# A change to a kernel

A Trainium2 kernel in Tile. Each change is traced through the code before it is run; then its result is given, and at the end why.

## The inputs

From the reference program:

~~~python
kernel_name = 'mk_conv_preact_d2_conv_nchw384_25aa02'
def setup_inputs(seed: int = 0):
    np.random.seed(seed)
    _w = jnp.asarray
    def _rec_inputs():
        import jax
        import jax.numpy as jnp
        _gk = jax.random.key(seed)
        x = -0.0001538 + 1 * jax.random.normal(jax.random.fold_in(_gk, 1), (4, 384, 64, 64), jnp.float32)
        return x
    x = _rec_inputs()
    def _L0_conv_setup():
        import jax, jax.numpy as jnp
        import numpy as np
        DIM = 384
        D_STATE = 16
        D_CONV = 4
        EXPAND = 2
        D_INNER = EXPAND * DIM
        DT_RANK = DIM // 16
        B_SZ, H_SP, W_SP = (4, 64, 64)
        def _silu(v):
            return v * jax.nn.sigmoid(v)
        key = jax.random.key(seed)
        ks = jax.random.split(key, 12)
        s = lambda k, shape, scale: jax.random.normal(k, shape, dtype=jnp.float32) * scale
        x = jax.random.normal(ks[0], (B_SZ, DIM, H_SP, W_SP), dtype=jnp.float32)
        inputs = {'x': x, 'ln_w': jnp.ones((DIM,), jnp.float32), 'ln_b': jnp.zeros((DIM,), jnp.float32), 'in_proj_w': s(ks[1], (2 * D_INNER, DIM), DIM ** (-0.5)), 'conv_w': s(ks[2], (D_INNER, 1, D_CONV), D_CONV ** (-0.5)), 'conv_b': s(ks[3], (D_INNER,), 0.02), 'x_proj_w': s(ks[4], (DT_RANK + 2 * D_STATE, D_INNER), D_INNER ** (-0.5)), 'dt_w': s(ks[5], (D_INNER, DT_RANK), DT_RANK ** (-0.5)), 'dt_b': s(ks[6], (D_INNER,), 0.5) - 4.0, 'A_log': jnp.log(jnp.broadcast_to(jnp.arange(1, D_STATE + 1, dtype=jnp.float32), (D_INNER, D_STATE))), 'D': jnp.ones((D_INNER,), jnp.float32), 'out_proj_w': s(ks[7], (DIM, D_INNER), D_INNER ** (-0.5))}
        return inputs
    _L0_conv_all = _L0_conv_setup()
    _L0_conv_in = {k: v for k, v in _L0_conv_all.items() if k in ('ln_w', 'ln_b', 'in_proj_w', 'conv_w', 'conv_b', 'x_proj_w', 'dt_w', 'dt_b', 'A_log', 'D', 'out_proj_w', )}
    del _L0_conv_all
    def _L1_conv_setup():
        import jax, jax.numpy as jnp
        import numpy as np
        K, P, S, HEADS = (3, 1, 2, 12)
        key = jax.random.key(seed)
        ks = jax.random.split(key, 6)
        B, C, H, W = (8, 384, 64, 64)
        k4h = K ** 4 * HEADS
        return {'x': jax.random.normal(ks[0], (B, C, H, W), jnp.float32), 'attn_w': jax.random.normal(ks[1], (k4h, C), jnp.float32) * 0.02, 'attn_b': jnp.zeros((k4h,), jnp.float32), 'conv_w': jax.random.normal(ks[2], (K * K * C, C), jnp.float32) * np.sqrt(2.0 / (K * K * C)), 'proj_w': jax.random.normal(ks[3], (C, C), jnp.float32) * 0.02, 'proj_b': jnp.zeros((C,), jnp.float32)}
    _L1_conv_all = _L1_conv_setup()
    _L1_conv_in = {k: v for k, v in _L1_conv_all.items() if k in ('attn_w', 'attn_b', 'conv_w', 'proj_w', 'proj_b', )}
    del _L1_conv_all
    return {
        "x": x,
        "L0_conv_ln_w": _L0_conv_in["ln_w"],
        "L0_conv_ln_b": _L0_conv_in["ln_b"],
        "L0_conv_in_proj_w": _L0_conv_in["in_proj_w"],
        "L0_conv_conv_w": _L0_conv_in["conv_w"],
        "L0_conv_conv_b": _L0_conv_in["conv_b"],
        "L0_conv_x_proj_w": _L0_conv_in["x_proj_w"],
        "L0_conv_dt_w": _L0_conv_in["dt_w"],
        "L0_conv_dt_b": _L0_conv_in["dt_b"],
        "L0_conv_A_log": _L0_conv_in["A_log"],
        "L0_conv_D": _L0_conv_in["D"],
        "L0_conv_out_proj_w": _L0_conv_in["out_proj_w"],
        "L1_conv_attn_w": _L1_conv_in["attn_w"],
        "L1_conv_attn_b": _L1_conv_in["attn_b"],
        "L1_conv_conv_w": _L1_conv_in["conv_w"],
        "L1_conv_proj_w": _L1_conv_in["proj_w"],
        "L1_conv_proj_b": _L1_conv_in["proj_b"],
    }
~~~

## The kernel

This version passes the check below. Parts that the changes do not touch are left out, as marked.

~~~python
from contextlib import ExitStack
import concourse.bass as bass
import concourse.tile as tile
from concourse import mybir
from concourse._compat import with_exitstack
F32 = mybir.dt.float32
AF = mybir.ActivationFunctionType
ALU = mybir.AluOpType
AX = mybir.AxisListType
P = 128
C = 384
NCB = C // P
DI = 768
NJ = DI // P
NS = 16
RK = 24
KC = 4
TM = 241
CG = 32
NQ = DI // CG
NG = NS // 4
HEADS = 12
HD = C // HEADS
KK = 9
GW = 11
EXP_LN = "natural_log_exp_and_others"
class InOrder:
    def __init__(self, tc, engine):
        self.tc = tc
        self.engine = engine
    def __getattr__(self, name):
        issue = getattr(self.engine, name)
        def call(*args, **kwargs):
            return self.tc.keep_in_program_order(issue(*args, **kwargs))
        return call
def group_norm_coeffs(pe, ve, ae, gp, small, psum, blk12, mhalf, st, sc, bi):
    mv = small.tile([P, NCB, 2], F32, tag="mv", name="mv")
    neg = small.tile([P, 1], F32, tag="mg", name="neg")
    dev = small.tile([P, NCB], F32, tag="dev", name="dev")
    for cb in range(NCB):
        ve.bn_aggr(mv[:, cb, :], st[cb])
    yield False
    ps = psum.tile([P, 2, TM], F32, tag="mm", name="pm")
    for cb in range(NCB):
        pe.matmul(ps[:, 0, 0:1], blk12, mv[:, cb, 0:1], start=(cb == 0), stop=(cb == NCB - 1))
    yield True
    ae.mul(neg, ps[:, 0, 0:1], -1.0)
    ae.activation(dev, mv[:, :, 0], AF.Square, bias=neg)
    yield False
    ps = psum.tile([P, 2, TM], F32, tag="mm", name="pv")
    for cb in range(NCB):
        pe.matmul(ps[:, 0, 0:1], blk12, mv[:, cb, 1:2], start=(cb == 0), stop=False)
    for cb in range(NCB):
        pe.matmul(ps[:, 0, 0:1], blk12, dev[:, cb : cb + 1], start=False, stop=(cb == NCB - 1))
    yield True
    ve.tensor_scalar_add(sc, ps[:, 0, 0:1], 1e-5)
    gp.tensor_tensor(sc, sc, mhalf[:, 0:1], ALU.pow)
    yield False
    ae.mul(bi, neg, sc)
@with_exitstack
def mamba_layer(ctx, tc, x, w, x1, sc1, bi1, consts, behind):
    nc = tc.nc
    B, _, L = x.shape
    blk12, ident, eps, one = consts
    pe, ve, ae, gp, sp = (
        InOrder(tc, e) for e in (nc.tensor, nc.vector, nc.scalar, nc.gpsimd, nc.sync)
    )
    wp = ctx.enter_context(tc.tile_pool(name="wp", bufs=1))
    small = ctx.enter_context(tc.tile_pool(name="small", bufs=2))
    io = ctx.enter_context(tc.tile_pool(name="io", bufs=2))
    fronts = ExitStack()
    wf = fronts.enter_context(tc.tile_pool(name="wf", bufs=1, side="right"))
    iof = fronts.enter_context(tc.tile_pool(name="iof", bufs=3, side="right"))
    front = fronts.enter_context(tc.tile_pool(name="front", bufs=1, side="right"))
    cross = ctx.enter_context(tc.tile_pool(name="cross", bufs=2))
    rep = ctx.enter_context(tc.tile_pool(name="rep", bufs=3))
    scan = ctx.enter_context(tc.tile_pool(name="scan", bufs=5))
    dram = ctx.enter_context(tc.tile_pool(name="dscr", bufs=3, space=bass.MemoryType.DRAM))
    pmm = ctx.enter_context(tc.tile_pool(name="pmm", bufs=2, space=bass.MemoryType.PSUM))
    pbb = ctx.enter_context(tc.tile_pool(name="pbb", bufs=1, space=bass.MemoryType.PSUM))
    pda = ctx.enter_context(tc.tile_pool(name="pda", bufs=1, space=bass.MemoryType.PSUM))
    py = ctx.enter_context(tc.tile_pool(name="py", bufs=1, space=bass.MemoryType.PSUM))
    def load(name, shape, pool=wp):
        t = pool.tile(shape, F32, tag=name, name=name)
        sp.dma_start(t, w[name])
        return t
    mhalf = wp.tile([P, 2], F32, tag="mhalf", name="mhalf")
    gp.memset(mhalf, -0.5)
    XT = 256
    XS = 512
    NX = L // XS
    coeffs = {}
    xstats = {}
    def x_load(b, i):
        n, cb = divmod(i, NCB)
        if i == 0:
            xstats[b] = small.tile([P, NCB, NX, 6], F32, tag="xst", name="xst", bufs=1)
        xs = iof.tile([P, NCB, XT], F32, tag="xt", name="xs").rearrange("p cb l -> p (cb l)")[:, :XS]
        sp.dma_start(xs, x[b, :, n * XS : (n + 1) * XS].rearrange("(p cb) l -> p cb l", cb=NCB)[:, cb])
        return xs
    def x_stat(b, i, xs):
        n, cb = divmod(i, NCB)
        ve.bn_stats(xstats[b][:, cb, n, :], xs)
    norms = []
    def x_coeffs(b):
        st = [xstats[b][:, cb].rearrange("p a s -> p (a s)") for cb in range(NCB)]
        sc = small.tile([P, 1], F32, tag="sc0", name="sc0")
        bi = small.tile([P, 1], F32, tag="bi0", name="bi0")
        avs = small.tile([P, P], F32, tag="avs", name="avs")
        bc = small.tile([P, 1], F32, tag="bc0", name="bc0")
        def parts():
            yield from group_norm_coeffs(pe, ve, ae, gp, small, pmm, blk12, mhalf, st, sc, bi)
            ae.mul(avs, avg, sc)
            yield False
            pb = pmm.tile([P, 2, TM], F32, tag="mm", name="pb")
            pe.matmul(pb[:, 0, 0:1], avg, bi, start=True, stop=True)
            yield True
            ve.scalar_tensor_tensor(bc, pb[:, 0, 0:1], -float(NCB), bi, ALU.mult, ALU.add)
        norms.append([parts(), False])
        coeffs[b] = (sc, avs, bc)
    def norm_part(reads):
        if norms and norms[0][1] == reads:
            norms[0][1] = next(norms[0][0], None)
            if norms[0][1] is None:
                norms.pop(0)
    avg = load("avg", [P, P], wf)
# ... lines 127 to 131 left out
    win = wf.tile([P, NCB, 2 * DI], F32, tag="win", name="win")
# ... lines 133 to 136 left out
    KX = 2 * NS + RK + 1
    xd = wf.tile([2 * CG, 1 + TM], F32, tag="xd", name="xd")
    gp.memset(xd, 1.0)
    wdt = wf.tile([KX, DI], F32, tag="wdt", name="wdt")
    sp.dma_start(wdt[2 * NS :, :], w["wdt"])
    alog = load("alog", [P, NQ, NG])
    sel = load("sel", [2 * NS, NG // 2, P], wf)
    cdiag = wf.tile([P, NJ, KC, P], F32, tag="cdiag", name="cdiag")
    ddiag = wp.tile([P, NJ, P], F32, tag="ddiag", name="ddiag")
    def w_taps(j0, j1):
        for j in range(j0, j1):
            for k in range(KC):
                gp.tensor_scalar(cdiag[:, j, k, :], ident, cw[:, j, k : k + 1], None, ALU.mult)
    pw = py.tile([P, TM], F32, tag="y", name="pw")
    bxz = wf.tile([P, 2 * NJ], F32, tag="bxz", name="bxz")
    cws = wf.tile([P, NJ], F32, tag="cws", name="cws")
    pad = wf.tile([P, NJ], F32, tag="pad", name="pad")
    def w_bias(j0, j1):
        for j in range(j0, j1):
            for cb in range(NCB):
                pe.matmul(
                    pw[:, j : j + 1],
                    win[:, cb, j * P : (j + 1) * P],
                    lnb[:, cb : cb + 1],
                    start=(cb == 0),
                    stop=(cb == NCB - 1),
                )
    def w_scale(half):
        js = slice(NJ * half, NJ * (half + 1))
        ve.tensor_copy(bxz[:, js], pw[:, js])
        for cb in range(NCB):
            part = win[:, cb, DI * half : DI * (half + 1)]
            ve.tensor_scalar(part, part, lnw[:, cb : cb + 1], None, ALU.mult)
    ae.preload_act_table_set(EXP_LN)
    aneg = wp.tile([P, NQ, NG], F32, tag="aneg", name="aneg")
    assert L == -(-L // TM) * TM - 1
    chunks = [(b, ci, t0, min(TM, L - t0)) for b in range(B) for ci, t0 in enumerate(range(0, L, TM))]
    NC = -(-L // TM)
    NU = NQ // 2
# ... lines 176 to 179 left out
    def f_load(c):
        c.xt = iof.tile([P, NCB, XT], F32, tag="xt", name="xt")
        sp.dma_start(
            c.xt[:, :, : c.n], x[c.b, :, c.t0 : c.t0 + c.n].rearrange("(p cb) l -> p cb l", cb=NCB)
        )
        if c.n < TM:
            gp.memset(c.xt[:, :, c.n : TM], 0.0)
    def f_mean(c):
        t = c.t
        c.sc, avs, c.bias = coeffs[c.b]
        c.ps = pmm.tile([P, 2, TM], F32, tag="mm", name="ps_ln")
        for cb in range(NCB):
            pe.matmul(c.ps[:, 0, :t], avs, c.xt[:, cb, :t], start=(cb == 0), stop=(cb == NCB - 1))
    def f_center(c, u=None):
        t = c.t
        c.u = front.tile([P, NCB, TM], F32, tag="u", name="u", bufs=2) if u is None else u
        ve.scalar_tensor_tensor(
            c.u[:, :, :t],
            c.xt[:, :, :t],
            c.sc,
            c.ps[:, 0:1, :t].to_broadcast([P, NCB, t]),
            ALU.mult,
            ALU.subtract,
        )
    def f_square(c):
        t, u = c.t, c.u
        c.sq = front.tile([P, NCB, TM], F32, tag="sq", name="sq")
        ae.activation(c.sq[:, :, :t], u[:, :, :t], AF.Square, bias=c.bias)
    def f_var(c):
        half = (c.t + 1) // 2
        c.spans = [(0, half), (c.t - half, half)]
        pv = pmm.tile([P, 2, TM], F32, tag="mm", name="ps_var")
        for i, (k0, n) in enumerate(c.spans):
            for cb in range(NCB):
                pe.matmul(
                    pv[:n, i, 0:1], c.sq[:, cb, k0 : k0 + n], onesc, start=(cb == 0), stop=(cb == NCB - 1)
                )
        c.pv = pv
    def f_root(c):
        n = c.spans[0][1]
        c.vs = front.tile([P, 2], F32, tag="vs", name="vs")
        ve.tensor_scalar_add(c.vs[:n, :], c.pv[:n, :, 0], 1e-5)
    def f_pow(c):
        n = c.spans[0][1]
        gp.tensor_tensor(c.vs[:n, :], c.vs[:n, :], mhalf[:n, :], ALU.pow)
    def f_rs(c):
        c.ps = pmm.tile([P, 2, TM], F32, tag="mm", name="ps_rs")
        for i, (k0, n) in enumerate(c.spans):
            pe.matmul(
                c.ps[:, 0, k0 : k0 + n],
                c.vs[:n, i : i + 1].to_broadcast([n, P]),
                ident[:n, :n],
                start=True,
                stop=True,
            )
    def f_scale(c):
        t, u = c.t, c.u
        ve.scalar_tensor_tensor(
            u[:, :, :t],
            u[:, :, :t],
            c.bias,
            c.ps[:, 0:1, :t].to_broadcast([P, NCB, t]),
            ALU.add,
            ALU.mult,
        )
    def project(c, jj):
        t = c.t
        pp = pmm.tile([P, 2, TM], F32, tag="mm", name="ps_in")
# ... lines 248 to 257 left out
    def f_x(c, jj):
        t = c.t
        if jj == 0:
            c.xb = front.tile([P, NJ, KC - 1 + TM], F32, tag="xb", name="xb")
# ... lines 262 to 267 left out
        if jj == NJ // 2 - 1 and c.t0 + c.n < L:
            halo[c.b] = small.tile([P, NJ, KC - 1], F32, tag="halo", name="halo")
            ae.copy(halo[c.b], c.xb[:, :, t : t + KC - 1])
    def f_conv(c, jj):
        t = c.t
        if jj == 0:
            c.xc = cross.tile([P, NJ, 1 + TM], F32, tag="xc", name="xc", bufs=3)
        pp = pmm.tile([P, 2, TM], F32, tag="mm", name="ps_cv")
# ... lines 276 to 281 left out
        for h in range(2):
            j = 2 * jj + h
            ae.activation(c.xc[:, j, 1:], pp[:, h, :t], AF.Identity, bias=cbias[:, j : j + 1])
    def f_z(c, jj):
        if jj == 0:
            c.zs = cross.tile([P, NJ, 1 + TM], F32, tag="zs", name="zs", bufs=3)
        pp = project(c, NJ // 2 + jj)
        for h in range(2):
            j = 2 * jj + h
            ae.activation(
                c.zs[:, j, 1:], pp[:, h, : c.t], AF.Identity, bias=bxz[:, NJ + j : NJ + j + 1]
            )
    def silu(c, name):
        g = getattr(c, name)
        ae.activation(g[:, :, 1:], g[:, :, 1:], AF.Silu)
        if c.ci == 0:
            gp.memset(g[:, :, 0:1], 0.0)
    def f_silu(c, *names):
        for name in names:
            silu(c, name)
        ae.preload_act_table_set(EXP_LN)
        if c.ci > 0:
            for name in names:
                ae.copy(getattr(c, name)[:, :, 0:1], getattr(c.last, name)[:, :, TM:])
    def f_bc(c):
        t = c.t
        px = pmm.tile([P, 2, TM], F32, tag="mm", name="ps_xd")
        for j in range(NJ):
            pe.matmul(
                px[: 2 * NS + RK, 0, :t], wx[:, j, :], c.xc[:, j, 1:], start=(j == 0), stop=(j == NJ - 1)
            )
        c.px = px
    def f_xd(c):
        t, px = c.t, c.px
        ae.copy(xd[: 2 * NS, 0:1], xd[: 2 * NS, TM:])
        ae.copy(xd[: 2 * NS + RK, 1:], px[: 2 * NS + RK, 0, :t])
        bcd = dram.tile([2, NG, 4, TM], F32, tag="bcd", name="bcd")
        for k in range(2):
            sp.dma_start(bcd[k].rearrange("g r t -> (g r) t"), xd[NS * k : NS * (k + 1), 1 - k : 1 - k + TM])
        c.bcd = bcd
    def f_dt(c, jj):
        t = c.t
        if jj == 0:
            c.dt = front.tile([P, NJ, TM], F32, tag="dt", name="dt")
        pp = pmm.tile([P, 2, TM], F32, tag="mm", name="ps_dt")
        for h in range(2):
            j = 2 * jj + h
            pe.matmul(
                pp[:, h, :t], wdt[2 * NS :, j * P : (j + 1) * P], xd[2 * NS : KX, 1:], start=True, stop=True
            )
        ae.activation(c.dt[:, 2 * jj : 2 * jj + 2, :t], pp[:, :, :t], AF.Exp)
    def f_store(v, name):
        d = dram.tile([NJ, CG, 4, TM], F32, tag=name, name=name)
        for q in range(4):
            sp.dma_start(d[:, :, q, :].rearrange("j c t -> c j t"), v[CG * q : CG * (q + 1)])
        return d
    def f_log(c):
        t = c.t
        ae.activation(c.dt[:, :, :t], c.dt[:, :, :t], AF.Ln, bias=one)
        c.dtd = f_store(c.dt, "dtd")
    def f_spread(c):
        t = c.t
        c.bc = []
        for k in range(2):
            m = cross.tile([P, 15 * k + NG * TM], F32, tag=f"bc{k}", name=f"bc{k}")[:, 15 * k :]
            m = m.rearrange("p (g t) -> p g t", g=NG)
            for r in range(4):
                sp.dma_start(
                    m[CG * r : CG * (r + 1)], c.bcd[k, :, r, :].unsqueeze(0).to_broadcast([CG, NG, TM])
                )
            c.bc.append(m)
    def f_b(c):
        for g in range(ND):
            pe.matmul(bp[:, g, : c.t], sel[:, g, :], xd[: 2 * NS, 1:], start=True, stop=True)
    def f_plog(c, jj):
        c.pl = pmm.tile([P, 2, TM], F32, tag="mm", name="ps_lg")
        ae.activation(c.pl, c.dt[:, 2 * jj : 2 * jj + 2, :], AF.Ln, bias=one)
    def f_dtx(c, jj):
        if jj == 0:
            c.dtx = front.tile([P, NJ, TM], F32, tag="dtx", name="dtx")
        ve.tensor_mul(c.dtx[:, 2 * jj : 2 * jj + 2, :], c.pl, c.xc[:, 2 * jj : 2 * jj + 2, 1:])
        if jj == NJ // 2 - 1:
            c.dxd = f_store(c.dtx, "dxd")
    EARLY, READY, SCAN, POOL, MID, LATE = range(6)
    def at(f, *args):
        def part(c):
            f(c, *args)
        part.f = f
        return part
    plan = {
# ... lines 372 to 388 left out
        (12, LATE): [at(f_conv, 2)],
        (13, POOL): [at(f_silu, "xc", "zs")],
        (14, POOL): [f_bc],
        (15, EARLY): [f_xd],
# ... lines 393 to 411 left out
    def chunk(k):
        if k not in live:
            c = live[k] = Chunk()
            c.b, c.ci, c.t0, c.n = chunks[k]
            c.t, c.last = TM, live.get(k - 1)
        return live[k]
    def catch_up(s, when):
        for r, w in sorted(plan):
            n = 6 * r + w
            if 0 <= n < 6 * 20 and ((n - 40) * 23 // 41 if n < 81 else 23 + (n - 81) * 22 // 36) == 6 * s + when:
                for part in plan[r, w]:
                    f = getattr(part, "f", None)
                    if f is f_silu:
                        silu(first, "zs")
                    if f is not f_x:
                        part(second)
    def parts(s, when):
        if s < 0:
            if s == -1 and when == POOL:
                for jj in range(NJ // 2):
                    f_x(second, jj)
            return
        for k in range(s // NU + 3, s // NU - 4, -1):
            if 0 <= k < len(chunks):
                r = s - NU * (k - 2)
                if k == 1 and r < 20:
                    catch_up(s, when)
                    continue
                for part in plan.get((r, when), []) + ends.get((r - 3 * NU, when), []):
                    part(chunk(k))
    das = [pda.tile([P, 1024], F32, tag=f"da{i}", name=f"da{i}") for i in range(2)]
    for da in das:
        ve.memset(da[:, : NG * (1 + TM)].rearrange("p (g s) -> p g s", g=NG)[:, :, 0:1], 0.0)
    bp = pbb.tile([P, 2, TM], F32, tag="bp", name="bp")
    ND = NG // 2
    units = {}
    states = {}
    class Unit:
        def __init__(self, n):
            k, m = divmod(n, NU)
            self.c = live[k]
            self.t = self.c.t
            self.seg = 1 + self.t
            self.j, h = divmod(m, 2)
            self.i0 = 2 * h
            self.q0 = 4 * self.j + self.i0
            self.first = h == 0
    def unit(n):
        if not 0 <= n < NU * len(chunks):
            return None
        if n not in units:
            units[n] = Unit(n)
        return units[n]
    def s_fetch(n):
        u, u2 = unit(n), unit(n + 1)
        c, t = u.c, u.t
        u.dtr = u2.dtr = rep.tile([P, 4, TM], F32, tag="dtr", name="dtr")
        dxr = rep.tile([P, 2, 496], F32, tag="dxr", name="dxr")[:, :, : 2 * TM]
        for m, d in ((dxr, c.dxd), (u.dtr.rearrange("p (a i) t -> p a (i t)", a=2), c.dtd)):
            for r in range(4):
                sp.dma_start(m[CG * r : CG * (r + 1)], d[u.j].rearrange("c (a i) t -> c a (i t)", a=2))
        dxr = dxr.rearrange("p a (i t) -> p a i t", i=2)
        u.dxr, u2.dxr = dxr[:, 0], dxr[:, 1]
    def s_inputs(u):
        c, t = u.c, u.t
        if c.t0 == 0 and u.q0 == 0:
            states[c.b] = small.tile([P, NQ, NG], F32, tag="st", name="st")
            ve.memset(states[c.b], 0.0)
        u.st = states[c.b]
        u.h = scan.tile([P, 2 * NG * (1 + TM)], F32, tag="h", name="h")
        u.h4 = u.h[:, : 2 * NG * u.seg].rearrange("p (k g s) -> p k g s", k=2, g=NG)
        gp.tensor_mul(
            u.h4[:, :, ND:, 1:],
            u.dxr[:, :, :t].unsqueeze(2).to_broadcast([P, 2, NG - ND, t]),
            c.bc[0][:, ND:, :t].unsqueeze(1).to_broadcast([P, 2, NG - ND, t]),
        )
    def s_inputs2(u):
        t = u.t
        ve.tensor_mul(
            u.h4[:, :, :ND, 1:],
            u.dxr[:, :, :t].unsqueeze(2).to_broadcast([P, 2, ND, t]),
            bp[:, :, :t].unsqueeze(1).to_broadcast([P, 2, ND, t]),
        )
    def s_decay(u, k):
        da, seg = das[k], u.seg
        for g in range(NG):
            ae.activation(
                da[:, g * seg + 1 : (g + 1) * seg],
                u.dtr[:, u.i0 + k, : u.t],
                AF.Exp,
                scale=aneg[:, u.q0 + k, g : g + 1],
            )
    def s_scan(u, k):
        hk = u.h[:, k * NG * u.seg : (k + 1) * NG * u.seg]
        ve.tensor_tensor_scan(hk, das[k][:, : NG * u.seg], hk, 0.0, ALU.mult, ALU.add)
    def s_carry(u):
        ae.copy(u.h4[:, :, :, 0:1], u.st[:, u.q0 : u.q0 + 2, :].unsqueeze(3))
    def s_save(u):
        ae.copy(u.st[:, u.q0 : u.q0 + 2, :].unsqueeze(3), u.h4[:, :, :, TM:])
    def s_outputs(u):
        gp.tensor_mul(
            u.h4[:, :, :, :TM], u.h4[:, :, :, :TM], u.c.bc[1].unsqueeze(1).to_broadcast([P, 2, NG, TM])
        )
    def s_sum(u, u2):
        c, t = u.c, u.t
        y = py.tile([P, TM], F32, tag="y", name="y")
        pe.matmul(y[:, :t], ddiag[:, u.j, :], c.xc[:, u.j, :TM], start=True, stop=False, skip_group_check=True)
        for g in range(NG):
            for i in range(4):
                h4 = (u, u2)[i // 2].h4
                pe.matmul(
                    y[CG * i : CG * (i + 1), :t],
                    ssum,
                    h4[:, i % 2, g, :TM],
                    start=False,
                    stop=(g == NG - 1),
                    skip_group_check=True,
                )
        u2.y = y
    def s_gate(u):
        c, t = u.c, u.t
        ve.tensor_mul(c.zs[:, u.j, :t], u.y[:, :t], c.zs[:, u.j, :t])
    st1 = {}
    def e_tokens(c, v):
        return v[c.b, :, c.t0 - 1 + c.lo : c.t0 - 1 + TM].rearrange("(p cb) l -> p cb l", cb=NCB)
    def e_load(c):
        c.lo = 1 if c.ci == 0 else 0
        c.xr = io.tile([P, NCB, XT], F32, tag="xr", name="xr")
        sp.dma_start(c.xr[:, :, c.lo : TM], e_tokens(c, x))
    def e_project(c, cb):
        lo = c.lo
        po = pmm.tile([P, 2, TM], F32, tag="mm", name="ps_out")
        pe.matmul(po[:, 0, lo:], ident, c.xr[:, cb, lo:TM], start=True, stop=False)
        for j in range(NJ):
            pe.matmul(po[:, 0, lo:], wout[:, j, cb, :], c.zs[:, j, lo:TM], start=False, stop=(j == NJ - 1))
        ae.copy(c.xr[:, cb, lo:TM], po[:, 0, lo:])
    def e_store(c):
        if c.ci == 0:
            st1[c.b] = small.tile([P, NCB, NC, 6], F32, tag="st1", name="st1")
        for cb in range(NCB):
            ve.bn_stats(st1[c.b][:, cb, c.ci, :], c.xr[:, cb, c.lo : TM])
        sp.dma_start(e_tokens(c, x1), c.xr[:, :, c.lo : TM])
        if c.ci == NC - 1:
            b = c.b
            st = [st1[b][:, cb].rearrange("p a s -> p (a s)") for cb in range(NCB)]
            made = group_norm_coeffs(
                pe, ve, ae, gp, small, pmm, blk12, mhalf, st, sc1[:, b : b + 1], bi1[:, b : b + 1]
            )
            norms.append([made, False])
    first, second, third = chunk(0), chunk(1), chunk(2)
    f_load(first)
    f_load(second)
    f_load(third)
    sp.dma_start(win[:, :, DI:], w["win"][:, :, DI:])
    ssum = load("ssum", [P, CG])
    dvec = load("dvec", [P, NJ])
# ... lines 568 to 603 left out
    f_center(third, io.tile([P, NCB, XT], F32, tag="xr", name="u"))
# ... lines 605 to 626 left out
    for j in range(NJ):
        gp.tensor_scalar(ddiag[:, j, :], ident, dvec[:, j : j + 1], None, ALU.mult)
    for jj in range(NJ // 2):
        f_z(first, jj)
    pending = []
    front_end = NU * (len(chunks) - 1) - 1
    for s in range(-4, NU * (len(chunks) + 2)):
        k, m = divmod(s, NU)
        if m % 2 == 0 and unit(s + 4) is not None:
            s_fetch(s + 4)
        parts(s, EARLY)
        if m % 4 == 3 or s >= NU * len(chunks):
            norm_part(False)
        if (u := unit(s + 1)) is not None:
            s_inputs2(u)
        if (u := unit(s - 3)) is not None and not u.first:
            s_gate(u)
        parts(s, READY)
        b, ci = chunks[k][:2] if 0 <= k < len(chunks) else (B, 0)
        if b + 1 < B:
            n, e = divmod(NU * ci + m - 3, NU // 2)
            if e == 0 and 0 < n <= NCB * NX:
                x_stat(b + 1, n - 1, pending.pop())
            if e == 1 and 0 <= n < NCB * NX:
                pending.append(x_load(b + 1, n))
            if e == 2 and n == NCB * NX:
                x_coeffs(b + 1)
        for i in range(2):
            if (u := unit(s)) is not None:
                s_scan(u, i)
            if i == 1:
                parts(s, SCAN)
            if (u := unit(s + 1)) is not None:
                if i == 0:
                    s_carry(u)
                s_decay(u, i)
            if i == 0 and (u := unit(s - 1)) is not None:
                s_save(u)
        if (u := unit(s - 1)) is not None:
            s_outputs(u)
        norm_part(True)
        parts(s, POOL)
        if (u := unit(s + 2)) is not None:
            s_inputs(u)
        if (u := unit(s - 2)) is not None and not u.first:
            s_sum(unit(s - 3), u)
        parts(s, MID)
        parts(s, LATE)
        if s == front_end:
            fronts.close()
        if s >= front_end:
            over = das[0] if s >= NU * len(chunks) - 1 else None
            behind(lambda: pmm.tile([P, 2, TM], F32, tag="mm", name="psv").rearrange("p a b -> p (a b)"), over)
NR = 4
ROWS = 2 * NR + 1
class OutlookTile:
    def __init__(self, i, H, W):
        self.NW = W // 2
        NT = H // (2 * NR)
        self.i, self.W = i, W
        self.b, self.t = divmod(i, NT)
        self.first, self.last = self.t == 0, self.t == NT - 1
        self.lo = 1 if self.first else 0
        self.vin, self.ain, self.bd = {}, {}, {}
    def load(self, sp, x1, xr):
        c, W = self, self.W
        for cb in range(NCB):
            sp.dma_start(
                xr[:, cb, c.lo :, :],
                x1[c.b, :, (2 * NR * c.t + c.lo - 1) * W : (2 * NR * c.t + ROWS - 1) * W].rearrange(
                    "(p cb) (r w) -> p cb r w", cb=NCB, w=W
                )[:, cb],
            )
        self.xr = xr
    def pixels(self, gp, ae, xp, sc1, bi1):
        c, W, b = self, self.W, self.b
        gp.memset(xp[:, 0, :, :, 0:1], 0.0)
        if c.first:
            gp.memset(xp[:, :, :, 0, :], 0.0)
        for kj in range(3):
            j0 = 1 if kj == 0 else 0
            w0 = 2 * j0 + kj - 1
            for odd in range(2):
                r0 = 1 if odd else 2 * c.lo
                i0 = NR + 1 if odd else c.lo
                i1 = ROWS if odd else NR + 1
                ae.activation(
                    xp[:, kj, :, i0:i1, j0:],
                    c.xr[:, :, r0:ROWS:2, w0 : W - 2 + kj : 2],
                    AF.Identity,
                    bias=bi1[:, b : b + 1],
                    scale=sc1[:, b : b + 1],
                )
            yield
        c.xf = xp.rearrange("p kj cb r w -> p kj cb (r w)")
    def pixel(self, q):
        ki, kj = divmod(q, 3)
        row = (0, NR + 1, 1)[ki]
        return self.xf[:, kj, :, row * self.NW : (row + NR) * self.NW]
    def pool(self, ve, t2, t3):
        self.t2 = t2
        ve.tensor_add(t2, self.pixel(4), self.pixel(5))
        ve.tensor_add(t3, self.pixel(7), self.pixel(8))
        ve.tensor_add(t2, t2, t3)
    def weights(self, pe, ve, ae, sp, psa, pool, wa, ab, ad):
        HO = HEADS * KK
        NH = HO * KK // 2
        for h in range(2):
            for cb in range(NCB):
# ... lines 736 to 741 left out
                )
        yield
        at = pool.tile([P, 2 * NH], F32, tag="at", name="at")
        ve.scalar_tensor_tensor(
# ... lines 746 to 753 left out
        mx = pool.tile([P, HO], F32, tag="mx", name="mx")
        ve.reduce_max(mx, at.rearrange("p (q a) -> p a q", q=KK), AX.X)
        ve.tensor_sub(qs, qs, mx.unsqueeze(1).to_broadcast([P, KK, HO]))
        yield
        ae.activation(at, at, AF.Exp, scale=float(HD) ** -0.5)
        rs = pool.tile([P, HO], F32, tag="rs", name="rs1")
# ... lines 760 to 762 left out
        sp.dma_start(ad[: P * KK, :].rearrange("(p q) a -> p (q a)", q=KK), at)
    def values(self, pe, wv, q, ps):
        pix = self.pixel(q)
        for cb in range(NCB):
            pe.matmul(ps, pix[:, cb, :], wv[:, cb, q, :], start=(cb == 0), stop=(cb == NCB - 1))
@with_exitstack
def outlook_layer(ctx, tc, x1, w, out, sc1, bi1, weights, ready):
    nc = tc.nc
    B, _, H, W = out.shape
    NW = W // 2
    NT = H // (2 * NR)
    HO = HEADS * KK
    NGW = 3
    VQ = 3
    pe, ve, ae, gp, sp = (
        InOrder(tc, e) for e in (nc.tensor, nc.vector, nc.scalar, nc.gpsimd, nc.sync)
    )
    wa, ab, wv, wpr, pb, own, vds, ads = (
        weights[name] for name in ("wa", "ab", "wv", "wpr", "pb", "own", "vds", "ads")
    )
    io = ctx.enter_context(tc.tile_pool(name="io1", bufs=3))
    act = ctx.enter_context(tc.tile_pool(name="act1", bufs=2))
    pa = ctx.enter_context(tc.tile_pool(name="pa", bufs=1, space=bass.MemoryType.PSUM))
    pv = ctx.enter_context(tc.tile_pool(name="pv", bufs=3, space=bass.MemoryType.PSUM))
    pt = ctx.enter_context(tc.tile_pool(name="pt", bufs=1, space=bass.MemoryType.PSUM))
    tiles = ready + [OutlookTile(i, H, W) for i in range(len(ready), B * NT)]
    def p_load(c):
        c.load(sp, x1, io.tile([P, NCB, ROWS, W], F32, tag="xr", name="xr"))
    def p_pixels(c):
        xp = act.tile([P, 3, NCB, ROWS, NW], F32, tag="xp", name="xp")
        for _ in c.pixels(gp, ae, xp, sc1, bi1):
            pass
        t2 = act.tile([P, NCB, NR * NW], F32, tag="t2", name="t2")
        t3 = act.tile([P, NCB, NR * NW], F32, tag="t3", name="t3", bufs=1)
        c.pool(ve, t2, t3)
    def p_weights(c):
        psa = pa.tile([P, 2, 512], F32, tag="psa", name="psa")
        c.made = c.weights(pe, ve, ae, sp, psa, act, wa, ab, ads[c.i % 2])
        next(c.made)
        next(c.made)
    def p_values(c, q):
        if q % VQ == 0:
            c.vst = act.tile([P, VQ, C], F32, tag="vst", name="vst", bufs=3)
        psv = pv.tile([P, 512], F32, tag="pv", name="psv")
        c.values(pe, wv, q, psv[:, :C])
        ae.copy(c.vst[:, q % VQ, :], psv[:, :C])
        if q % VQ == VQ - 1:
            sp.dma_start(
                vds[c.i % 2][: P * KK, :].rearrange("(p q) c -> p q c", q=KK)[:, q - VQ + 1 : q + 1, :], c.vst
            )
    def fetch(c, r, name, width, src):
        n = GW * KK
        dst = act.tile([n, NGW, width], F32, tag=name, name=name, bufs=3)
        for g in range(NGW):
            row = (r * NW + g * GW) * KK
            sp.dma_start(dst[:, g, :], src[row : row + n, :])
        return dst
    def p_fetch_weights(c, r):
        c.ain[r] = fetch(c, r, "ain", HO, ads[c.i % 2])
    def p_fetch_values(c, r):
        c.vin[r] = fetch(c, r, "vin", C, vds[c.i % 2])
    def p_blocks(c, r, part, parts):
        n = GW * KK
        if part == 0:
            c.bd[r] = act.tile([n, NGW, GW, HO], F32, tag="bd", name="bd")
# ... lines 828 to 831 left out
        elif part == 0:
            for g in range(NGW):
                gp.tensor_mul(
                    bd[:, g],
                    c.ain[r][:, g : g + 1, :].to_broadcast([n, GW, HO]),
                    own.unsqueeze(2).to_broadcast([n, GW, HO]),
                )
    def p_attend(c, r):
        c.ps = ps = pt.tile([P, NCB, 512], F32, tag="ps", name="ps")
        for g in range(NGW):
            nw = min(GW, NW - g * GW)
            n = nw * KK
            for hg in range(NCB):
                for i in range(4):
                    k = 4 * hg + i
                    pe.matmul(
                        ps[HD * i : HD * (i + 1), hg, g * GW * KK : g * GW * KK + n],
                        c.vin[r][:n, g, k * HD : (k + 1) * HD],
                        c.bd[r][:n, g, :nw, k * KK : (k + 1) * KK],
                        start=True,
                        stop=True,
                    )
    def p_fold(c, r):
        if r == 0:
            c.fold = fold = act.tile([P, NCB, ROWS, W + 2], F32, tag="fold", name="fold")
            if c.first:
                gp.memset(fold, 0.0)
            else:
                gp.memset(fold[:, :, 1:, :], 0.0)
                gp.tensor_copy(fold[:, :, 0, :], tiles[c.i - 1].fold[:, :, ROWS - 1, :])
        for hg in range(NCB):
            src = c.ps[:, hg, : NW * KK].rearrange("p (w ki kj) -> p ki w kj", ki=3, kj=3)
            dst = c.fold[:, hg, 2 * r : 2 * r + 3, 0:W].rearrange("p ki (w kj) -> p ki w kj", kj=2)
            ve.tensor_add(dst, dst, src[:, :, :, 0:2])
            dst = c.fold[:, hg, 2 * r : 2 * r + 3, 2 : W + 1 : 2]
            ve.tensor_add(dst, dst, src[:, :, :, 2])
    def p_project(c, r0, r1):
        if r0 == c.lo:
            c.ot = io.tile([P, NCB, ROWS, W], F32, tag="ot", name="ot", bufs=1)
# ... lines 871 to 873 left out
        for cb in range(NCB):
            for q0, q1 in spans:
                n = (q1 - q0) * W
                pso = pv.tile([P, 512], F32, tag="pv", name="pso")
# ... lines 878 to 885 left out
                ve.scalar_tensor_tensor(
                    c.ot[:, cb, q0:q1, :],
                    pso[:, :n].rearrange("p (r w) -> p r w", w=W),
                    pb[:, cb : cb + 1],
                    c.xr[:, cb, q0:q1, :],
                    ALU.add,
                    ALU.add,
# ... lines 893 to 898 left out
    def tile_at(i):
        return tiles[i] if 0 <= i < len(tiles) else None
    def ahead(old, mid, r):
        return (old, r) if r < NR else (mid, r - NR)
    for i in range(-1, len(tiles)):
        new, mid, old = tile_at(i + 2), tile_at(i + 1), tile_at(i)
        for r in range(NR):
            if old and r == 0:
                p_fetch_values(old, 0)
            if old and r + 1 < NR:
                p_fetch_values(old, r + 1)
            if mid and r == (1 if i == 0 else 0) and mid not in ready:
                p_weights(mid)
            c, k = ahead(old, mid, r + 2)
# ... lines 913 to 915 left out
            qs = ((0, 1, 2), (3, 4), (5, 6), (7, 8))[r]
            for n, q in enumerate(qs):
                if c:
                    p_blocks(c, k, n, len(qs))
                if mid and mid not in ready:
                    p_values(mid, q)
            if mid and r == (1 if i == 0 else 0) and mid not in ready:
                next(mid.made, None)
            if r == 0:
                if (done := tile_at(i - 1)) and done is not tiles[-1]:
                    p_project(done, done.lo, ROWS if done.last else 2 * NR)
                if new and new not in ready:
                    p_load(new)
            if old:
                p_attend(old, r)
                p_fold(old, r)
            if old is tiles[-1] and r > 0:
                p_project(old, (old.lo, 4, 6)[r - 1], (4, 6, ROWS)[r - 1])
            if i < 0 and r == 1:
                for c in ready:
                    p_load(c)
            if r == (0 if i < 0 else 2) and new and new not in ready:
                p_pixels(new)
def outlook_before(ctx, tc, w, x1, H, W, sc1, bi1, dram, weights, ready):
    nc = tc.nc
    pe, ve, ae, gp, sp = (
        InOrder(tc, e) for e in (nc.tensor, nc.vector, nc.scalar, nc.gpsimd, nc.sync)
    )
    NW = W // 2
    HO = HEADS * KK
    wp = ctx.enter_context(tc.tile_pool(name="wv1", bufs=1, side="right"))
    wv = weights["wv"] = wp.tile([P, NCB, KK, C], F32, tag="wv", name="wv")
    t2 = wp.tile([P, NCB, NR * NW], F32, tag="t2", name="t2")
    c = OutlookTile(0, H, W)
    ready.append(c)
    with tc.tile_pool(name="before", bufs=1, side="right") as early:
        c.load(sp, x1, early.tile([P, NCB, ROWS, W], F32, tag="xr", name="xr"))
        zero = early.tile([KK, C], F32, tag="zero", name="zero")
        gp.memset(zero, 0.0)
        vds = weights["vds"] = [dram.tile([P * KK + KK, C], F32, tag=f"vd{i}", name=f"vd{i}") for i in range(2)]
        ads = weights["ads"] = [dram.tile([P * KK + KK, HO], F32, tag=f"ad{i}", name=f"ad{i}") for i in range(2)]
# ... lines 957 to 959 left out
        made = c.pixels(gp, ae, early.tile([P, 3, NCB, ROWS, NW], F32, tag="xp", name="xp"), sc1, bi1)
        for q in range(KK):
            sp.dma_start(wv[:, :, q, :], w["wv"][:, :, q, :])
            if q % 2:
                psum, over = yield
                next(made, None)
        for q in range(KK):
            ps = psum()
            c.values(pe, wv, q, ps[:, :C])
            v = early.tile([P, C], F32, tag="v", name="v", bufs=4)
            ae.copy(v, ps[:, :C])
            sp.dma_start(vds[0][: P * KK, :].rearrange("(p q) c -> p q c", q=KK)[:, q, :], v)
            if q % 2:
                psum, over = yield
        c.pool(ve, t2, early.tile([P, NCB, NR * NW], F32, tag="t3", name="t3"))
        yield
    wp = ctx.enter_context(tc.tile_pool(name="wp1", bufs=1, side="right"))
    na = HO * KK
# ... lines 978 to 984 left out
    for name, shape in shapes.items():
        weights[name] = wp.tile(shape, F32, tag=name, name=name)
    for cb in range(NCB):
        sp.dma_start(weights["wa"][:, cb], w["wa"][:, cb])
    for name in ("ab", "wpr", "pb", "own"):
        sp.dma_start(weights[name], w[name])
    while True:
        psum, over = yield
        if over is not None:
            break
    parts = c.weights(
# ... lines 996 to 998 left out
    for _ in range(4):
        yield
    next(parts)
    next(parts, None)
@with_exitstack
def layers(ctx, tc, w, out):
    nc = tc.nc
    x = w["x"]
    B, _, H, W = x.shape
    dram = ctx.enter_context(tc.tile_pool(name="dram", bufs=1, space=bass.MemoryType.DRAM))
    cp = ctx.enter_context(tc.tile_pool(name="cp", bufs=1))
    x1 = dram.tile([B, C, H * W], F32, tag="x1", name="x1")
    blk12 = cp.tile([P, P], F32, tag="blk12", name="blk12")
    nc.sync.dma_start(blk12, w["blk12"])
    ident = cp.tile([P, P], F32, tag="ident", name="ident")
    nc.sync.dma_start(ident, w["ident"])
    eps = cp.tile([P, 1], F32, tag="eps", name="eps")
    nc.gpsimd.memset(eps, 1e-5)
    one = cp.tile([P, 1], F32, tag="one", name="one")
    nc.gpsimd.memset(one, 1.0)
    sc1 = cp.tile([P, B], F32, tag="sc1", name="sc1")
    bi1 = cp.tile([P, B], F32, tag="bi1", name="bi1")
    consts = (blk12, ident, eps, one)
    weights, ready = {}, []
    later = outlook_before(ctx, tc, w, x1, H, W, sc1, bi1, dram, weights, ready)
    def behind(*room):
        try:
            later.send(room if started else None)
        except StopIteration:
            pass
        started.append(True)
    started = []
    mamba_layer(tc, x.rearrange("b c h w -> b c (h w)"), w, x1, sc1, bi1, consts, behind)
    outlook_layer(tc, x1, w, out, sc1, bi1, weights, ready)
def layouts(inputs):
    import numpy as np
    g = {k: np.asarray(v) for k, v in inputs.items()}
    c = np.ascontiguousarray
    def inner(v):
        v = v.reshape(NJ, P, *v.shape[1:])
        return c(np.swapaxes(v, 0, 1))
    a = {}
    a["x"] = c(g["x"])
# ... lines 1042 to 1046 left out
    wx = g["L0_conv_x_proj_w"]
    a["wx"] = inner(np.concatenate([wx[RK:], wx[:RK]], 0).T)
    a["wdt"] = c(np.concatenate([g["L0_conv_dt_w"].T, g["L0_conv_dt_b"][None]], 0))
    a["alog"] = c(
        g["L0_conv_A_log"].reshape(NQ, CG, NG, 4).transpose(3, 1, 0, 2).reshape(P, NQ, NG)
# ... lines 1052 to 1056 left out
    ab = g["L1_conv_attn_b"].reshape(HEADS * KK, KK).T.reshape(1, -1)
    a["ab"] = c(np.repeat(ab, P, 0))
    a["wv"] = c(g["L1_conv_conv_w"].reshape(KK, C, C).transpose(2, 0, 1).reshape(P, NCB, KK, C))
    wpr = g["L1_conv_proj_w"].T.reshape(NCB, P, P, NCB)
    a["wpr"] = c(wpr.transpose(1, 0, 3, 2))
    a["pb"] = c(g["L1_conv_proj_b"].reshape(P, NCB))
    f = np.float32
    a["ident"] = np.eye(P, dtype=f)
    a["avg"] = np.full((P, P), 1.0 / C, f)
    a["blk12"] = np.kron(np.eye(P // 4, dtype=f), np.full((4, 4), 1.0 / 12.0, f)).astype(f)
    a["onesc"] = np.full((P, 1), 1.0 / C, f)
    r = np.arange(P)
    k = np.arange(2 * NS)
    a["sel"] = c(
        np.stack([(k[:, None] == 4 * i + r[None, :] // CG).astype(f) for i in range(NG // 2)], 1)
    )
    a["own"] = np.repeat(np.eye(GW, dtype=f), KK, 0)
    a["ssum"] = (r[:, None] % CG == np.arange(CG)[None, :]).astype(f)
    return a
def kernel(**inputs):
    import concourse.bacc as bacc
    from concourse.bass_utils import run_bass_kernel_spmd
    arrays = {f"in_{k}": v for k, v in layouts(inputs).items()}
    nc = bacc.Bacc("TRN2", target_bir_lowering=False, num_devices=1)
    w = {
        k[3:]: nc.dram_tensor(k, v.shape, F32, kind="ExternalInput").ap() for k, v in arrays.items()
    }
    out = nc.dram_tensor("out", arrays["in_x"].shape, F32, kind="ExternalOutput").ap()
# ... lines 1085 to 1089 left out
~~~

## The check

Each version is built for the chip and then run in the instruction-level simulator with its race detector on. The run must end, and the outputs must be finite and agree with the reference within bounds. A version can fail by a data race, a semaphore race, a deadlock, NaN or inf, wrong values, a read of memory that it has not written, or a refusal by the build. The simulator fills memory that was never written with NaN and refuses most reads of bytes that still belong to an earlier tile. Tile gives a tile its slot at its first write; tiles of one tag take their slots in the order in which the code first writes them, while other ready work may be reordered; a deadlock over slots is found when the kernel is built. The race detector takes semaphore waits and drains, with what follows from them, as order. Queue order serves between TensorE's matmuls and transposes, except in the row-tile case below; on another engine it does not order a compute instruction's write after an earlier compute instruction's read, whatever the distance. It also counts as data races, when nothing orders them, two engines on one PSUM bank and 32-partition quadrant, reads included; two matmuls from different row tiles of one tiling mode into one bank and quadrant; and two Pool instructions in which different Q7 cores both read or both write the same 16 partitions, the cores being counted from each operand's start partition. A wait on an engine's compute instruction covers its earlier compute instructions. Most reads of SBUF or PSUM bytes last written under another tensor's name are refused, padding included.

## Change 1, to the kernel above

~~~diff
--- before.py
+++ after.py
@@ -33,25 +33,21 @@
         def call(*args, **kwargs):
             return self.tc.keep_in_program_order(issue(*args, **kwargs))
         return call
-def group_norm_coeffs(pe, ve, ae, gp, small, psum, blk12, mhalf, st, sc, bi):
-    mv = small.tile([P, NCB, 2], F32, tag="mv", name="mv")
+def group_norm_coeffs(pe, ve, ae, gp, small, psum, blk4, mhalf, st, sc, bi):
+    mv = small.tile([P, 2], F32, tag="mv", name="mv")
     neg = small.tile([P, 1], F32, tag="mg", name="neg")
-    dev = small.tile([P, NCB], F32, tag="dev", name="dev")
-    for cb in range(NCB):
-        ve.bn_aggr(mv[:, cb, :], st[cb])
+    dev = small.tile([P, 1], F32, tag="dev", name="dev")
+    ve.bn_aggr(mv, st)
     yield False
     ps = psum.tile([P, 2, TM], F32, tag="mm", name="pm")
-    for cb in range(NCB):
-        pe.matmul(ps[:, 0, 0:1], blk12, mv[:, cb, 0:1], start=(cb == 0), stop=(cb == NCB - 1))
+    pe.matmul(ps[:, 0, 0:1], blk4, mv[:, 0:1], start=True, stop=True)
     yield True
     ae.mul(neg, ps[:, 0, 0:1], -1.0)
-    ae.activation(dev, mv[:, :, 0], AF.Square, bias=neg)
+    ae.activation(dev, mv[:, 0:1], AF.Square, bias=neg)
     yield False
     ps = psum.tile([P, 2, TM], F32, tag="mm", name="pv")
-    for cb in range(NCB):
-        pe.matmul(ps[:, 0, 0:1], blk12, mv[:, cb, 1:2], start=(cb == 0), stop=False)
-    for cb in range(NCB):
-        pe.matmul(ps[:, 0, 0:1], blk12, dev[:, cb : cb + 1], start=False, stop=(cb == NCB - 1))
+    pe.matmul(ps[:, 0, 0:1], blk4, mv[:, 1:2], start=True, stop=False)
+    pe.matmul(ps[:, 0, 0:1], blk4, dev, start=False, stop=True)
     yield True
     ve.tensor_scalar_add(sc, ps[:, 0, 0:1], 1e-5)
     gp.tensor_tensor(sc, sc, mhalf[:, 0:1], ALU.pow)
@@ -61,7 +57,7 @@
 def mamba_layer(ctx, tc, x, w, x1, sc1, bi1, consts, behind):
     nc = tc.nc
     B, _, L = x.shape
-    blk12, ident, eps, one = consts
+    blk4, ident, eps, one = consts
     pe, ve, ae, gp, sp = (
         InOrder(tc, e) for e in (nc.tensor, nc.vector, nc.scalar, nc.gpsimd, nc.sync)
     )
@@ -103,13 +99,13 @@
         ve.bn_stats(xstats[b][:, cb, n, :], xs)
     norms = []
     def x_coeffs(b):
-        st = [xstats[b][:, cb].rearrange("p a s -> p (a s)") for cb in range(NCB)]
+        st = xstats[b].rearrange("p cb a s -> p (cb a s)")
         sc = small.tile([P, 1], F32, tag="sc0", name="sc0")
         bi = small.tile([P, 1], F32, tag="bi0", name="bi0")
         avs = small.tile([P, P], F32, tag="avs", name="avs")
         bc = small.tile([P, 1], F32, tag="bc0", name="bc0")
         def parts():
-            yield from group_norm_coeffs(pe, ve, ae, gp, small, pmm, blk12, mhalf, st, sc, bi)
+            yield from group_norm_coeffs(pe, ve, ae, gp, small, pmm, blk4, mhalf, st, sc, bi)
             ae.mul(avs, avg, sc)
             yield False
             pb = pmm.tile([P, 2, TM], F32, tag="mm", name="pb")
@@ -514,7 +510,9 @@
         )
     def s_sum(u, u2):
         c, t = u.c, u.t
-        y = py.tile([P, TM], F32, tag="y", name="y")
+        if u.j % 2 == 0:
+            c.y = py.tile([P, 2, TM], F32, tag="y", name="y")
+        y = c.y[:, u.j % 2]
         pe.matmul(y[:, :t], ddiag[:, u.j, :], c.xc[:, u.j, :TM], start=True, stop=False, skip_group_check=True)
         for g in range(NG):
             for i in range(4):
@@ -527,10 +525,10 @@
                     stop=(g == NG - 1),
                     skip_group_check=True,
                 )
-        u2.y = y
     def s_gate(u):
         c, t = u.c, u.t
-        ve.tensor_mul(c.zs[:, u.j, :t], u.y[:, :t], c.zs[:, u.j, :t])
+        zs = c.zs[:, u.j - 1 : u.j + 1, :t]
+        ve.tensor_mul(zs, c.y[:, :, :t], zs)
     st1 = {}
     def e_tokens(c, v):
         return v[c.b, :, c.t0 - 1 + c.lo : c.t0 - 1 + TM].rearrange("(p cb) l -> p cb l", cb=NCB)
@@ -547,15 +545,15 @@
         ae.copy(c.xr[:, cb, lo:TM], po[:, 0, lo:])
     def e_store(c):
         if c.ci == 0:
-            st1[c.b] = small.tile([P, NCB, NC, 6], F32, tag="st1", name="st1")
-        for cb in range(NCB):
-            ve.bn_stats(st1[c.b][:, cb, c.ci, :], c.xr[:, cb, c.lo : TM])
+            st1[c.b] = small.tile([P, 2, NC, 6], F32, tag="st1", name="st1")
+        for i, cbs in enumerate((slice(0, 2), slice(2, NCB))):
+            ve.bn_stats(st1[c.b][:, i, c.ci, :], c.xr[:, cbs, c.lo : TM])
         sp.dma_start(e_tokens(c, x1), c.xr[:, :, c.lo : TM])
         if c.ci == NC - 1:
             b = c.b
-            st = [st1[b][:, cb].rearrange("p a s -> p (a s)") for cb in range(NCB)]
+            st = st1[b].rearrange("p i a s -> p (i a s)")
             made = group_norm_coeffs(
-                pe, ve, ae, gp, small, pmm, blk12, mhalf, st, sc1[:, b : b + 1], bi1[:, b : b + 1]
+                pe, ve, ae, gp, small, pmm, blk4, mhalf, st, sc1[:, b : b + 1], bi1[:, b : b + 1]
             )
             norms.append([made, False])
     first, second, third = chunk(0), chunk(1), chunk(2)
@@ -639,7 +637,7 @@
             norm_part(False)
         if (u := unit(s + 1)) is not None:
             s_inputs2(u)
-        if (u := unit(s - 3)) is not None and not u.first:
+        if (u := unit(s - 3)) is not None and not u.first and u.j % 2:
             s_gate(u)
         parts(s, READY)
         b, ci = chunks[k][:2] if 0 <= k < len(chunks) else (B, 0)
@@ -1008,8 +1006,8 @@
     dram = ctx.enter_context(tc.tile_pool(name="dram", bufs=1, space=bass.MemoryType.DRAM))
     cp = ctx.enter_context(tc.tile_pool(name="cp", bufs=1))
     x1 = dram.tile([B, C, H * W], F32, tag="x1", name="x1")
-    blk12 = cp.tile([P, P], F32, tag="blk12", name="blk12")
-    nc.sync.dma_start(blk12, w["blk12"])
+    blk4 = cp.tile([P, P], F32, tag="blk4", name="blk4")
+    nc.sync.dma_start(blk4, w["blk4"])
     ident = cp.tile([P, P], F32, tag="ident", name="ident")
     nc.sync.dma_start(ident, w["ident"])
     eps = cp.tile([P, 1], F32, tag="eps", name="eps")
@@ -1018,7 +1016,7 @@
     nc.gpsimd.memset(one, 1.0)
     sc1 = cp.tile([P, B], F32, tag="sc1", name="sc1")
     bi1 = cp.tile([P, B], F32, tag="bi1", name="bi1")
-    consts = (blk12, ident, eps, one)
+    consts = (blk4, ident, eps, one)
     weights, ready = {}, []
     later = outlook_before(ctx, tc, w, x1, H, W, sc1, bi1, dram, weights, ready)
     def behind(*room):
@@ -1063,7 +1061,7 @@
     f = np.float32
     a["ident"] = np.eye(P, dtype=f)
     a["avg"] = np.full((P, P), 1.0 / C, f)
-    a["blk12"] = np.kron(np.eye(P // 4, dtype=f), np.full((4, 4), 1.0 / 12.0, f)).astype(f)
+    a["blk4"] = np.kron(np.eye(P // 4, dtype=f), np.full((4, 4), 1.0 / 4.0, f)).astype(f)
     a["onesc"] = np.full((P, 1), 1.0 / C, f)
     r = np.arange(P)
     k = np.arange(2 * NS)
~~~

### Trace

**Step 1. The diff, in order.**
- `group_norm_coeffs`: `mv` goes from [P, 3, 2] to [P, 2] and `dev` from [P, 3] to [P, 1]. There is one `bn_aggr`, and the matmuls drop from 3 and 6 to 1 and 2 (tags `mv`, `dev`, `mm`).
- `mamba_layer` and `x_coeffs`: `blk12` becomes `blk4`, and `st` is one flat view of `xstats[b]`.
- `s_sum`: the `y` tile becomes [P, 2, TM], held on the chunk as `c.y` and allocated for even `j` only (pool `py`, bufs=1).
- `s_gate` and its call: one multiply over two `j`, run for odd `j` only.
- `e_store`: `st1` becomes [P, 2, NC, 6], with two `bn_stats` per chunk, the first over two channel blocks.
- `layers` and `layouts`: the constant `blk4` holds 1/4 in 4x4 blocks.

**Step 2. Is the new group arithmetic the same number?** Channels are laid out by `"(p cb) l -> p cb l"`, so partition p holds channels 3p to 3p+2. Four partitions make 12 channels, one group.
- Every channel has L = 4096 tokens, so each partition's mean covers 3·4096 values with equal weight. The group mean is the average of four partition means: 1/4.
- The variance is the average of the within-partition variance plus the average of (mean_p − mean)². The code sums `blk4 @ mv[:, 1:2]` and `blk4 @ dev`, with `dev` = Square(mv0 + neg) and `neg` = −mean. These are exactly those terms.
- Only the first matmul has `start=True`, and the second has `start=False, stop=True`. Both write column 0 of one bank over 128 partitions, so the second accumulates.

The formula holds.

**Step 3. Do the statistics cover every element once, with the right weights?**
- `xstats[b]` is [P, 3, 8, 6]. Flattened, `"p cb a s -> p (cb a s)"` is 144 contiguous values. `x_stat` writes each (cb, n) slot over 512 elements, so all counts are equal. Index 0 is (n=0, cb=0) and the last is n=7, cb=2.
- `st1` is [P, 2, 17, 6], since 17·241 = 4097 and the assert gives L = 4096. Slot i=0 takes `c.xr[:, 0:2, lo:TM]`: 480 elements at ci=0 and 482 afterwards. Slot i=1 takes 240 and then 241. The tiles ci=0, 8 and 16 all write both slots. The flat length is 204, and every value is written before `ci == NC - 1` aggregates.

Does `bn_aggr` weigh by count? The passing code already merges slots of 240 and 241 elements, but those are too close to prove it. The six-value record (two triples for each call) suggests count, mean and a second moment. The Trainium skill does not state the record's contents. If the weights were ignored, block 2 would count double, a visible bias. This remains a small residual risk.

**Step 4. Is `bn_stats` legal on a [P, 2, 241] input?** The block stride is XT = 256 and the run 241, so the two free dims cannot merge. An operand is a start address with several step/num pairs, so the access pattern can be encoded. The count of 482 stays below the 512 that `x_stat` already passes in one call. Whether the builder accepts a three-dimensional input with a [P, 6] output is not shown by the printed lines. It stays open as the second residual risk.

**Step 5. Does the wide `y` fit and keep its bank?** 2·241·4 = 1928 bytes, under the 2048 of a bank. Tag `y` is shared with `pw` [P, 241], which also takes one bank after padding. Banks: pmm 2, pbb 1, pda 2 tiles of 4 KiB = 4, py 1. That totals 8, as before.

**Step 6. Does the second half's `start=True` damage the first half?** For odd j, `pe.matmul(y[:, :t], ddiag..., start=True)` writes columns 241 to 481 of the bank on all quadrants. The Trainium skill's PSUM page says such a matmul clears the bits of the whole bank and leaves the data. The even half was complete: its last matmul, g=3, i=3, is earlier in TensorE order, and nothing adds to that half again. Its sums therefore stay.

Within the odd half, the `ddiag` matmul sets the bits of its columns on all quadrants. The sixteen `ssum` matmuls with `start=False` then accumulate per 32-partition quadrant. All have K=128 from partition 0, so there is no second row tile. The interleaving is sequential, and the groups never overlap.

**Step 7. The order of sum, gate and reuse, by hand.** NU = 24//2 = 12. Take chunk 0, units 0 to 11.
- s=3: u = unit(1), j=0. `s_sum` allocates `c.y` and writes half 0.
- s=4: unit(1) has j=0, so there is no gate.
- s=5: unit(3), j=1, half 1.
- s=6: gate for unit(3): `zs[:, 0:2]`.
- s=7: unit(5), j=2, new `c.y`. The single slot frees after the s=6 gate, which comes earlier in program order.
- Last: s=11, j=4; s=13, j=5; s=14, gate `zs[:, 4:6]`. At s=15 chunk 1 allocates its own `c.y`.

Could the gate see the wrong chunk? `u.c` for unit(11) is chunk 0, and its `c.y` is the j=4 tile. A middle trip, unit(12k+7), has j=3 and gates 2:4. Both halves are written over t = TM = 241 columns before the read, so no stale padding is touched. The slot wait runs backward in program order only, so no cycle forms.

**Step 8. Does gating even `j` two steps later expose anyone?** Readers of `zs`:
- `e_project` reads all six j. The last gate, j=5, stays at 12k+14, so a reader that was right for j=5 is right for j=4.
- `f_silu` of the next chunk copies column `TM:` = 241. The gate writes columns 0 to 240, a disjoint range.
- `silu` on zs must precede the gate. The gate moved later, so that margin grows.

**Step 9. The new gate's operands.** `c.y[:, :, :t]` and `zs` are both [P, 2, 241]. There is one PSUM input and one SBUF input, and the output equals the input range exactly. VectorE may take one PSUM tensor. TensorE's next write to this bank waits through the tile's release, and no TensorE write lies between the half-1 sum and the gate except to other banks. No bank conflict appears.

**Step 10. Names.** `w["blk4"]` comes from the `layouts` key through `in_blk4`. No printed `blk12` or `u.y` remains. The remaining lines of f_conv, f_x, kernel, layouts, outlook_before, p_blocks, p_project, project and weights are out of sight. So is `Chunk`, whose attributes are set freely in the printed lines. The pool sizes of `mv`, `dev` and `st1` only shrink.

**Step 11. Weighing.** No printed line leads to a failure. The riskiest new access is the half-1 `start=True` in a bank still holding half 0. It closes on finished data and on the gate's placement under `not u.first and u.j % 2`. What stays open is the builder's treatment of a two-block `bn_stats` and the weighting by count. The forecast is a pass.

Verdict before the run: it passes the check (chance of passing: 86 in 100).

### Result

The version passed the check.

## Why change 1 passed

A near version read memory that it had not written, or went out of bounds:

~~~text
RuntimeError: Attempt to read data for sbuf tensor st1_1900 (id: 185) accessed memory that's uninitialized
~~~

From that version to this one (the hunks that bear on the fault; 6 others are left out):

~~~diff
--- before.py
+++ after.py
@@ -34,23 +34,19 @@
             return self.tc.keep_in_program_order(issue(*args, **kwargs))
         return call
-def group_norm_coeffs(pe, ve, ae, gp, small, psum, blk12, mhalf, st, sc, bi):
-    mv = small.tile([P, NCB, 2], F32, tag="mv", name="mv")
+def group_norm_coeffs(pe, ve, ae, gp, small, psum, blk4, mhalf, st, sc, bi):
+    mv = small.tile([P, 2], F32, tag="mv", name="mv")
     neg = small.tile([P, 1], F32, tag="mg", name="neg")
-    dev = small.tile([P, NCB], F32, tag="dev", name="dev")
-    for cb in range(NCB):
-        ve.bn_aggr(mv[:, cb, :], st[cb])
+    dev = small.tile([P, 1], F32, tag="dev", name="dev")
+    ve.bn_aggr(mv, st)
     yield False
     ps = psum.tile([P, 2, TM], F32, tag="mm", name="pm")
-    for cb in range(NCB):
-        pe.matmul(ps[:, 0, 0:1], blk12, mv[:, cb, 0:1], start=(cb == 0), stop=(cb == NCB - 1))
+    pe.matmul(ps[:, 0, 0:1], blk4, mv[:, 0:1], start=True, stop=True)
     yield True
     ae.mul(neg, ps[:, 0, 0:1], -1.0)
-    ae.activation(dev, mv[:, :, 0], AF.Square, bias=neg)
+    ae.activation(dev, mv[:, 0:1], AF.Square, bias=neg)
     yield False
     ps = psum.tile([P, 2, TM], F32, tag="mm", name="pv")
-    for cb in range(NCB):
-        pe.matmul(ps[:, 0, 0:1], blk12, mv[:, cb, 1:2], start=(cb == 0), stop=False)
-    for cb in range(NCB):
-        pe.matmul(ps[:, 0, 0:1], blk12, dev[:, cb : cb + 1], start=False, stop=(cb == NCB - 1))
+    pe.matmul(ps[:, 0, 0:1], blk4, mv[:, 1:2], start=True, stop=False)
+    pe.matmul(ps[:, 0, 0:1], blk4, dev, start=False, stop=True)
     yield True
     ve.tensor_scalar_add(sc, ps[:, 0, 0:1], 1e-5)
@@ -556,7 +552,7 @@
         if c.ci == NC - 1:
             b = c.b
-            st = [st1[b][:, cb].rearrange("p a s -> p (a s)") for cb in range(NCB)]
+            st = st1[b].rearrange("p i a s -> p (i a s)")
             made = group_norm_coeffs(
-                pe, ve, ae, gp, small, pmm, blk12, mhalf, st, sc1[:, b : b + 1], bi1[:, b : b + 1]
+                pe, ve, ae, gp, small, pmm, blk4, mhalf, st, sc1[:, b : b + 1], bi1[:, b : b + 1]
             )
             norms.append([made, False])
@@ -1011,6 +1007,6 @@
     cp = ctx.enter_context(tc.tile_pool(name="cp", bufs=1))
     x1 = dram.tile([B, C, H * W], F32, tag="x1", name="x1")
-    blk12 = cp.tile([P, P], F32, tag="blk12", name="blk12")
-    nc.sync.dma_start(blk12, w["blk12"])
+    blk4 = cp.tile([P, P], F32, tag="blk4", name="blk4")
+    nc.sync.dma_start(blk4, w["blk4"])
     ident = cp.tile([P, P], F32, tag="ident", name="ident")
     nc.sync.dma_start(ident, w["ident"])
~~~

The easiest place to break was the statistics record of the second layer. `e_store` now makes only two `bn_stats` calls per chunk, for `slice(0, 2)` and `slice(2, NCB)`, so only indices `i` = 0 and 1 are written.

Two lines keep that right. `st1[c.b] = small.tile([P, 2, NC, 6], ...)` has exactly two slots, and `st = st1[b].rearrange("p i a s -> p (i a s)")` reads 2·17·6 = 204 values, all written by the 17 chunks, the last of them just above the `if c.ci == NC - 1` that aggregates.

The near version still read `st1[b][:, cb] ... for cb in range(NCB)`, three slices, and the printed hunks show no change to the two-call loop. Its tile line is not printed, but the read reached memory of `st1`, so the tile still had a third slot, as `[P, NCB, NC, 6]` gives. Its third slice, 17·6 = 102 values, has no writer, and `bn_aggr` on it read uninitialized memory, which is what the message says of `st1_1900`.

The deciding rule is the one behind the message: most reads of bytes never written are refused, this `bn_aggr` read among them.

With the three channel blocks merged into one mean and variance per partition, the group average needs `blk4` with 1/4, since four partitions make a group of 12 channels. The wide `y` holds as well: the odd half's `start=True` clears bits, not data (PSUM skill page), and `s_gate` reads only after both halves.

The trace in hindsight. Step 3 decided it: both slots are written in each of the 17 chunks and 204 values are read, which is the point where the near version failed.

Step 2 says that each partition's mean covers 3·4096 values "with equal weight", resting on L = 4096 per channel; that holds if the slots are merged by count, the doubt that step 3 names. Step 6 says "All have K=128 from partition 0", which agrees with `ssum` [P, CG].



The pass settles two doubts for this check: the builder accepts the two-block `bn_stats` input (step 4), and merging counts of 482 and 241 agrees with the reference within bounds (step 3). Neither is settled for a chip: not run. Step 10 rested partly on left-out lines.

To carry over. When a loop that fills a statistics tile makes fewer calls, check that the tile's shape and the aggregating read shrink to the same slots, and that the averaging constant matches what each record now covers.
